# A change to a kernel

A Trainium2 kernel in Tile for eight cores. Each change is traced through the code before it is run; then its result is given, and at the end why.

## The inputs

From the reference program:

~~~python
kernel_name = 'mk_seq_postln_d1_jaxref_r4_1cc643'
_drawn_inputs = setup_float32
def setup_float32(seed: int=0):
    np.random.seed(seed)
    _w = jnp.asarray
    def _L0_attn_setup():
        import jax, jax.numpy as jnp
        import numpy as np
        B, T, C = (4, 512, 256)
        H = 16
        D = C // H
        key = jax.random.key(0)
        k1, k2, k3, k4, k5 = jax.random.split(key, 5)
        s = 0.02
        return {'x': jax.random.normal(k1, (B, T, C), dtype=jnp.float32), 'Wqkv': jax.random.normal(k2, (C, 3 * C), dtype=jnp.float32) * s, 'bqkv': jnp.zeros((3 * C,), dtype=jnp.float32), 'Wout': jax.random.normal(k3, (C, C), dtype=jnp.float32) * s, 'bout': jnp.zeros((C,), dtype=jnp.float32)}
    _L0_attn_in = _L0_attn_setup()
    def _L0_ffn_setup():
        import jax, jax.numpy as jnp
        import numpy as np
        D_IN, D_HID = (256, 1024)
        def _ternary(key, shape):
            return jax.random.randint(key, shape, -1, 2).astype(jnp.float32)
        def _tlin(x, w, s):
            return jnp.einsum('bsi,oi->bso', x, w) * s
        key = jax.random.key(0)
        ks = jax.random.split(key, 12)
        inv = lambda fan: 1.0 / np.sqrt(fan).astype(np.float32)
        return {'x': jax.random.normal(ks[0], (4, 512, D_IN), dtype=jnp.float32), 'w1_w': _ternary(ks[1], (D_HID, D_IN)), 'w1_s': jax.random.uniform(ks[2], (D_HID,), dtype=jnp.float32) * inv(D_IN), 'w2_w': _ternary(ks[3], (D_HID, D_IN)), 'w2_s': jax.random.uniform(ks[4], (D_HID,), dtype=jnp.float32) * inv(D_IN), 'h1_w': _ternary(ks[5], (D_HID, D_HID)), 'h1_s': jax.random.uniform(ks[6], (D_HID,), dtype=jnp.float32) * inv(D_HID), 'h2_w': _ternary(ks[7], (D_HID, D_HID)), 'h2_s': jax.random.uniform(ks[8], (D_HID,), dtype=jnp.float32) * inv(D_HID), 'w3_w': _ternary(ks[9], (D_IN, D_HID)), 'w3_s': jax.random.uniform(ks[10], (D_IN,), dtype=jnp.float32) * inv(D_HID)}
    _L0_ffn_in = _L0_ffn_setup()
    _d = {'L0_attn_x': _L0_attn_in['x'], 'L0_attn_Wqkv': _L0_attn_in['Wqkv'], 'L0_attn_bqkv': _L0_attn_in['bqkv'], 'L0_attn_Wout': _L0_attn_in['Wout'], 'L0_attn_bout': _L0_attn_in['bout'], 'L0_ffn_w1_w': _L0_ffn_in['w1_w'], 'L0_ffn_w1_s': _L0_ffn_in['w1_s'], 'L0_ffn_w2_w': _L0_ffn_in['w2_w'], 'L0_ffn_w2_s': _L0_ffn_in['w2_s'], 'L0_ffn_h1_w': _L0_ffn_in['h1_w'], 'L0_ffn_h1_s': _L0_ffn_in['h1_s'], 'L0_ffn_h2_w': _L0_ffn_in['h2_w'], 'L0_ffn_h2_s': _L0_ffn_in['h2_s'], 'L0_ffn_w3_w': _L0_ffn_in['w3_w'], 'L0_ffn_w3_s': _L0_ffn_in['w3_s']}
    _x0 = _d['L0_attn_x']
    _d['L0_attn_x'] = jax.random.normal(jax.random.fold_in(jax.random.key(0), 1), (16, 512, 256), dtype=_x0.dtype)
    del _x0
    return _d
def setup_float32(seed=0):
    import zlib
    import numpy as np
    out = dict(_drawn_inputs(seed))
    spreads = {'L0_attn_bqkv': (0.0, 0.1), 'L0_attn_bout': (0.0, 0.1)}
    factors = {'L0_attn_Wqkv': 4.786,
     'L0_ffn_w1_w': 8.0,
     'L0_ffn_w1_s': 8.0,
     'L0_ffn_w2_w': 8.0,
     'L0_ffn_w2_s': 8.0,
     'L0_ffn_h1_w': 8.0,
     'L0_ffn_h1_s': 8.0,
     'L0_ffn_h2_w': 8.0,
     'L0_ffn_h2_s': 8.0,
     'L0_ffn_w3_w': 8.0,
     'L0_ffn_w3_s': 8.0}
    for name, (base, spread) in spreads.items():
        noise = np.random.default_rng([zlib.crc32(name.encode()), seed]).standard_normal(out[name].shape)
        drawn = base * np.exp(spread * noise) if base else spread * noise
        out[name] = jnp.asarray(drawn.astype(out[name].dtype))
    for name, factor in factors.items():
        out[name] = (out[name] * factor).astype(out[name].dtype)
    return out
def setup_inputs():
    return {k: jnp.asarray(v).astype(jnp.bfloat16) for k, v in setup_float32(0).items()}
~~~

## The kernel

This version passes the check below.

~~~python
import concourse.tile as tile
from concourse import bass, masks, mybir
BF = mybir.dt.bfloat16
F32 = mybir.dt.float32
I32 = mybir.dt.int32
ACT = mybir.ActivationFunctionType
ALU = mybir.AluOpType
AX = mybir.AxisListType
GROUPS = [list(range(8))]
LOW, HIGH = 1e-30, 1e26
def input_shard_spec():
    return {"L0_attn_x": (("core_a", "core_b", "hbm"), None, None)}
def kernel(tc, ins, outs):
    nc = tc.nc
    out = outs[0]
    with (
        tc.sbuf_pool(name="const", bufs=1) as cp,
        tc.sbuf_pool(name="work", bufs=2) as wp,
        tc.psum_pool(name="ps_s", bufs=1) as ps_s,
        tc.psum_pool(name="ps_v", bufs=1) as ps_v,
        tc.psum_pool(name="ps_m", bufs=3) as ps_m,
    ):
        Kernel(nc, tc, ins, out, cp, wp, ps_s, ps_v, ps_m).build()
class Kernel:
    def __init__(self, nc, tc, ins, out, cp, wp, ps_s, ps_v, ps_m):
        self.nc, self.tc, self.ins, self.out = nc, tc, ins, out
        self.cp, self.wp, self.ps_s, self.ps_v, self.ps_m = cp, wp, ps_s, ps_v, ps_m
    def at_bank(self, dtype=F32, cols=512):
        return self.ps_v.tile([128, cols], dtype, name="at", tag="at")
    def mm_bank(self, dtype=F32, cols=512):
        return self.ps_m.tile([128, cols], dtype, name="mm", tag="mm")
    def setup(self):
        nc, cp, ins = self.nc, self.cp, self.ins
        b = ins["L0_attn_bqkv"]
        brow = cp.tile([1, 512], BF, name="brow")
        nc.scalar.dma_start(out=brow[:], in_=b[0:512].rearrange("(o n) -> o n", o=1))
        self.one = cp.tile([1, 1], BF, name="one")
        nc.gpsimd.memset(self.one[:], 1.0)
        zero = cp.tile([128, 512], BF, name="zero")
        nc.vector.memset(zero[:], 0.0)
        self.zero = zero
        x = ins["L0_attn_x"].flatten_outer_dims() if hasattr(ins["L0_attn_x"], "flatten_outer_dims") else ins["L0_attn_x"][:, :, :].flatten_outer_dims()
        self.xT = cp.tile([128, 2, 1024], BF, name="xT")
        nc.sync.dma_start_transpose(self.xT[:], x)
        wqkv = cp.tile([128, 2, 768], BF, name="wqkv")
        rows = cp.tile([1, 32 * 32], BF, name="rows")
        nc.vector.memset(rows[:], 0.0)
        rv = rows[:].rearrange("o (h d) -> o h d", d=32)
        nc.vector.memset(rv[:, 16:32, 16:17], 1.0)
        nc.vector.tensor_copy(rv[:, :, 0:16], brow[:].rearrange("o (h d) -> o h d", d=16))
        nc.scalar.dma_start(out=wqkv[:], in_=ins["L0_attn_Wqkv"][:, :].rearrange("(k p) n -> p k n", p=128))
        bv = cp.tile([128, 256], BF, name="bv")
        nc.gpsimd.dma_start(out=bv[:], in_=b[512:768].partition_broadcast(128))
        self.bv = bv
        self.w1T = cp.tile([128, 2, 1024], BF, name="w1T")
        self.w2T = cp.tile([128, 2, 1024], BF, name="w2T")
        self.h1T = cp.tile([128, 8, 1024], BF, name="h1T")
        self.h2T = cp.tile([128, 8, 1024], BF, name="h2T")
        w3T = cp.tile([128, 8, 256], BF, name="w3T")
        for t, n in ((self.w1T, "w1_w"), (self.w2T, "w2_w"), (self.h1T, "h1_w"), (self.h2T, "h2_w"), (w3T, "w3_w")):
            nc.sync.dma_start_transpose(t[:], ins["L0_ffn_" + n][:, :])
        self.x_sb = cp.tile([128, 2, 4, 256], BF, name="x_sb")
        nc.gpsimd.dma_start(out=self.x_sb[:], in_=x.rearrange("(b t p) c -> p b t c", p=128, b=2))
        self.wout = cp.tile([128, 2, 256], BF, name="wout")
        nc.gpsimd.dma_start(out=self.wout[:], in_=ins["L0_attn_Wout"][:, :].rearrange("(k p) n -> p k n", p=128))
        self.bo = cp.tile([128, 256], BF, name="bo")
        nc.vector.memset(self.bo[:], 0.0)
        nc.gpsimd.dma_start(out=self.bo[0:1, :], in_=ins["L0_attn_bout"][:].rearrange("(o n) -> o n", o=1))
        s12 = cp.tile([128, 2, 1024], BF, name="s12")
        nc.gpsimd.dma_start(out=s12[:, 0, :], in_=ins["L0_ffn_w1_s"][:].partition_broadcast(128))
        nc.gpsimd.dma_start(out=s12[:, 1, :], in_=ins["L0_ffn_w2_s"][:].partition_broadcast(128))
        srow = cp.tile([16, 128], BF, name="srow")
        for i, n in enumerate(("h1_s", "h2_s")):
            nc.gpsimd.dma_start(out=srow[8 * i : 8 * i + 8, :], in_=ins["L0_ffn_" + n][:].rearrange("(m p) -> m p", p=128))
        s3 = cp.tile([128, 256], BF, name="s3")
        nc.gpsimd.dma_start(out=s3[:], in_=ins["L0_ffn_w3_s"][:].partition_broadcast(128))
        self.wqk = cp.tile([128, 2, 32, 32], BF, name="wqk")
        nc.vector.memset(self.wqk[:, 0, :, 16:32], 0.0)
        nc.vector.memset(self.wqk[:, 1, :, 16:32], 0.0)
        wv = wqkv[:].rearrange("p k (h d) -> p k h d", d=16)
        for k in range(2):
            nc.vector.tensor_copy(self.wqk[:, k, :, 0:16], wv[:, k, 0:32, :])
        self.wv = wqkv
        self.ident = cp.tile([128, 128], BF, name="ident")
        masks.make_identity(nc, self.ident[:])
        self.rows, self.srow = rows, srow
        self.bqk = cp.tile([128, 8], F32, name="bqk")
        self.sc = cp.tile([128, 2, 8], F32, name="sc")
        self.half = cp.tile([128, 2], F32, name="half")
        nc.gpsimd.memset(self.half[:], -0.5)
        self.ones_col = cp.tile([128, 1], BF, name="ones_col")
        nc.vector.memset(self.ones_col[:], 1.0)
        self.ones_row = cp.tile([128, 128], BF, name="ones_row")
        nc.gpsimd.memset(self.ones_row[:], 1.0)
        self.s12, self.s3, self.w3T = s12, s3, w3T
        self.q_all = cp.tile([128, 4, 4, 2, 128], BF, name="q_all")
        self.k_all = cp.tile([128, 4, 2, 4, 128], BF, name="k_all")
        self.qT = [self.q_all[:, c, :, :, :] for c in range(4)]
        self.kT = [self.k_all[:, :, :, c, :] for c in range(4)]
        self.v_all = cp.tile([128, 4, 4, 2, 4, 17], BF, name="v_all")
        nc.gpsimd.memset(self.v_all[:].rearrange("p c g b j d -> p (c g b j) d")[:, :, 16:17], 1.0)
        self.yT = [cp.tile([128, 2, 2, 128], BF, name=f"yT{c}") for c in range(4)]
        self.x1 = cp.tile([128, 4, 2, 256], BF, name="x1")
        self.x1T = cp.tile([128, 4, 2, 256], BF, name="x1T")
        self.rec = cp.tile([128, 8, 16], F32, name="rec")
        self.oc = cp.tile([128, 4, 2, 256], BF, name="oc")
        self.every = [cp.tile([128, 8, 2, 256], BF, name=f"every{c}") for c in range(3)]
        self.every.append([cp.tile([128, 8, 1, 256], BF, name=f"every3{b}") for b in range(2)])
    def table(self, func):
        e = self.wp.tile([1, 1], BF, name="e", tag="e", bufs=1)
        self.nc.scalar.activation(e[:], self.one[:], func)
    def warm_up(self):
        pw = self.mm_bank()
        for _ in range(11):
            self.nc.tensor.matmul(pw[:], lhsT=self.zero[:, 0:128], rhs=self.zero[:], start=True, stop=True)
    def bias_columns(self):
        nc = self.nc
        pb = self.at_bank()
        for m in range(8):
            nc.tensor.matmul(pb[:, m : m + 1], lhsT=self.rows[:, m * 128 : m * 128 + 128], rhs=self.one[:], start=True, stop=True)
        nc.vector.tensor_copy(self.bqk[:], pb[:, 0:8])
    def scale_columns(self):
        nc = self.nc
        pt = self.at_bank(BF, 1024)
        nc.tensor.transpose(pt[:, 0:16], self.srow[:], self.ident[0:16, 0:16])
        nc.vector.tensor_copy(self.sc[:], pt[:, 0:16].rearrange("p (a m) -> p a m", a=2))
    def make_mask(self):
        nc = self.nc
        self.mask = self.cp.tile([128, 128], BF, name="mask")
        nc.gpsimd.memset(self.mask[:], 1.0)
        nc.gpsimd.affine_select(
            out=self.mask[:], in_=self.mask[:], pattern=[[1, 128]], compare_op=ALU.is_ge, fill=0.0, base=0, channel_multiplier=-1
        )
    def scale_up(self, i, k, eng):
        w = (self.w1T, self.w2T)[i]
        eng.tensor_tensor(w[:, k, :], w[:, k, :], self.s12[:, i, :], op=ALU.mult)
    def scale_down(self):
        nc = self.nc
        for k in range(8):
            nc.gpsimd.tensor_tensor(self.w3T[:, k, :], self.w3T[:, k, :], self.s3[:], op=ALU.mult)
    def qkv(self, c, part, act):
        nc = self.nc
        xv = self.xT[:].rearrange("p k (b t q) -> p k b t q", b=2, t=4)
        wq = self.wqk[:].rearrange("p k h d -> p k (h d)")
        ps = self.mm_bank()
        if part < 4:
            for i in range(2):
                m = 2 * part + i
                for k in range(2):
                    nc.tensor.matmul(
                        ps[:, i * 256 : i * 256 + 256], lhsT=wq[:, k, m * 128 : m * 128 + 128], rhs=xv[:, k, :, c, :], start=k == 0, stop=k == 1
                    )
            dst = (self.qT if part < 2 else self.kT)[c][:, 2 * (part % 2) : 2 * (part % 2) + 2, :, :]
            src = ps[:].rearrange("p (g b q) -> p g b q", g=2, b=2)
            if act:
                for i in range(2):
                    nc.scalar.activation(dst[:, i, :, :], src[:, i, :, :], ACT.Identity, bias=self.bqk[:, 2 * part + i : 2 * part + i + 1])
            else:
                bias = self.bqk[:, 2 * part : 2 * part + 2].unsqueeze(2).unsqueeze(3).to_broadcast([128, 2, 2, 128])
                nc.vector.tensor_tensor(dst, src, bias, op=ALU.add)
            return
        for b in range(2):
            for k in range(2):
                nc.tensor.matmul(
                    ps[:, b * 256 : b * 256 + 256], lhsT=xv[:, k, b, c, :], rhs=self.wv[:, k, 512:768], start=k == 0, stop=k == 1
                )
        for b in range(2):
            nc.vector.tensor_tensor(
                self.v_all[:, c, :, b, :, 0:16],
                ps[:, b * 256 : b * 256 + 256].rearrange("p (g j d) -> p g j d", g=4, d=16),
                self.bv[:].rearrange("p (g j d) -> p g j d", g=4, d=16),
                op=ALU.add,
            )
    def check(self):
        nc, wp = self.nc, self.wp
        r = self.rec[:].rearrange("p t h -> p (t h)")
        low = wp.tile([128, 128], F32, name="low", tag="low", bufs=1)
        nc.vector.tensor_scalar(low[:], r, LOW, None, op0=ALU.is_ge)
        both = wp.tile([128, 128], F32, name="both", tag="both", bufs=1)
        nc.vector.scalar_tensor_tensor(both[:], r, HIGH, low[:], op0=ALU.is_le, op1=ALU.mult)
        num = wp.tile([128, 1], F32, name="num", tag="num", bufs=1)
        nc.vector.tensor_reduce(num[:], both[:], axis=AX.X, op=ALU.add)
        nb = wp.tile([128, 1], BF, name="nb", tag="nb", bufs=1)
        nc.vector.tensor_copy(nb[:], num[:])
        self.nb = nb
    def check_sum(self):
        nc, wp = self.nc, self.wp
        ps = self.at_bank()
        nc.tensor.matmul(ps[0:1, 0:1], lhsT=self.nb[:], rhs=self.ones_col[:], start=True, stop=True)
        cnt = wp.tile([1, 1], I32, name="cnt", tag="cnt", bufs=1)
        nc.vector.tensor_copy(cnt[:], ps[0:1, 0:1])
        self.cnt = cnt
    def true_max(self):
        nc, tc, wp = self.nc, self.tc, self.wp
        cm = wp.tile([128, 4, 512], BF, name="cm", tag="hh0", bufs=1)
        nc.gpsimd.memset(cm[:], 0.0)
        nc.gpsimd.affine_select(
            out=cm[:], in_=cm[:], pattern=[[128, 4], [-1, 512]], compare_op=ALU.is_ge, fill=-3.0e38, base=0, channel_multiplier=1
        )
        wide = wp.tile([128, 4, 32], BF, name="wide", tag="wide", bufs=1)
        nc.vector.memset(wide[:], 0.0)
        qf = self.q_all[:].rearrange("p c g b q -> p (c g b) q")
        kf = self.k_all[:].rearrange("p g b c q -> p (g b) (c q)")
        with tc.For_i(0, 4, 1) as t:
            with tc.For_i(0, 8, 1) as gb:
                qs = wp.tile([128, 128], BF, name="qs", tag="qs", bufs=1)
                ks = wp.tile([128, 512], BF, name="ks", tag="ks", bufs=1)
                nc.vector.tensor_copy(qs[:], qf[:, bass.ds(t * 8 + gb, 1), :].rearrange("p o q -> p (o q)"))
                nc.vector.tensor_copy(ks[:], kf[:, bass.ds(gb, 1), :].rearrange("p o q -> p (o q)"))
                neg = wp.tile([128, 4], F32, name="neg", tag="neg", bufs=1)
                for j in range(4):
                    ps = self.mm_bank()
                    nc.tensor.matmul(
                        ps[:], lhsT=qs[32 * j : 32 * j + 32, :], rhs=ks[32 * j : 32 * j + 32, :], start=True, stop=True, tile_position=(32 * j, 0)
                    )
                    s = wp.tile([128, 512], F32, name="s_row", tag="th")
                    nc.vector.tensor_tensor(s[:], ps[:], cm[:, bass.ds(t, 1), :].rearrange("p o n -> p (o n)"), op=ALU.add)
                    nc.vector.tensor_reduce(neg[:, j : j + 1], s[:], axis=AX.X, op=ALU.max, negate=True)
                nc.vector.tensor_copy(wide[:, :, 16], neg[:])
                pt = self.at_bank(BF, 1024)
                nc.tensor.transpose(pt[:, 0:128], wide[:].rearrange("p j d -> p (j d)"), self.ident[:])
                qn = wp.tile([128, 128], BF, name="qn", tag="qn", bufs=1)
                nc.vector.tensor_tensor(qn[:], qs[:], pt[:, 0:128], op=ALU.add)
                nc.vector.tensor_copy(qf[:, bass.ds(t * 8 + gb, 1), :].rearrange("p o q -> p (o q)"), qn[:])
    def scores(self, t, b, kt):
        nc = self.nc
        p = self.wp.tile([128, 16, 128], BF, name="pT", tag="pT", bufs=8)
        self.pT[t, b, kt] = p
        S = [self.ps_s.tile([128, 2, 512], F32, name=f"S{i}", tag=f"S{i}") for i in range(2)]
        for g in range(4):
            for j in range(4):
                nc.tensor.matmul(
                    S[j // 2][:, j % 2, g * 128 : g * 128 + 128],
                    lhsT=self.kT[kt][32 * j : 32 * j + 32, g, b, :],
                    rhs=self.qT[t][32 * j : 32 * j + 32, g, b, :],
                    start=True, stop=True, tile_position=(32 * j, 0),
                )
        for i in range(2):
            pv = p[:, 8 * i : 8 * i + 8, :]
            nc.scalar.activation(pv.rearrange("p h q -> p (h q)"), S[i][:].rearrange("p j n -> p (j n)"), ACT.Exp, scale=0.25)
            if kt == t and (t, i) != (0, 1):
                nc.gpsimd.affine_select(out=pv, in_=pv, pattern=[[0, 8], [1, 128]], compare_op=ALU.is_ge, fill=0.0, base=0, channel_multiplier=-1)
    def mask_first(self, b):
        pv = self.pT[0, b, 0][:, 8:16, :]
        self.nc.vector.tensor_tensor(pv, pv, self.mask[:].unsqueeze(1).to_broadcast([128, 8, 128]), op=ALU.mult)
    def values(self, t, b):
        nc = self.nc
        acc = self.at_bank()[:, 0:272].rearrange("p (h d) -> p h d", d=17)
        pT = [self.pT.pop((t, b, kt)) for kt in range(t + 1)]
        for j in range(4):
            for g in range(4):
                h = 4 * g + j
                for kt in range(t + 1):
                    nc.tensor.matmul(acc[:, h, :], lhsT=pT[kt][:, 4 * j + g, :], rhs=self.v_all[:, kt, g, b, j, :], start=kt == 0, stop=kt == t)
        rec = self.rec[:, 2 * t + b, :]
        nc.vector.reciprocal(rec, acc[:, :, 16])
        y = self.wp.tile([128, 16, 16], BF, name="y", tag="y")
        nc.vector.tensor_tensor(y[:], acc[:, :, 0:16], rec.unsqueeze(2).to_broadcast([128, 16, 16]), op=ALU.mult)
        self.y[t, b] = y
    def turn(self, t, b):
        nc = self.nc
        pt = self.at_bank(BF, 1024)
        yf = self.y.pop((t, b))[:].rearrange("p h d -> p (h d)")
        for k in range(2):
            nc.tensor.transpose(pt[:, k * 128 : k * 128 + 128], yf[:, k * 128 : k * 128 + 128], self.ident[:])
        nc.vector.tensor_copy(self.yT[t][:, :, b, :], pt[:, 0:256].rearrange("p (k q) -> p k q", k=2))
    def project(self, t):
        self.finish = self.out_projection(self.yT[t], self.x_sb[:, :, t, :], self.x1[:, t, :, :])
    def turn_x1(self, t):
        self.transpose_x1(self.x1[:, t, :, :], self.x1T[:, t, :, :])
    def out_projection(self, yT, x, x1):
        nc = self.nc
        po = self.mm_bank()
        for b in range(2):
            ob = po[:, b * 256 : b * 256 + 256]
            nc.tensor.matmul(ob, lhsT=self.ident[:], rhs=x[:, b, :], start=True, stop=False)
            nc.tensor.matmul(ob, lhsT=self.ones_row[:], rhs=self.bo[:], start=False, stop=False)
            for k in range(2):
                nc.tensor.matmul(ob, lhsT=yT[:, k, b, :], rhs=self.wout[:, k, :], start=False, stop=k == 1)
        return self.layernorm(po[:], x1)
    def transpose_x1(self, x1, x1T):
        nc = self.nc
        pt = self.at_bank(BF, 1024)
        for b in range(2):
            for k in range(2):
                nc.tensor.transpose(pt[:, k * 256 + b * 128 : k * 256 + b * 128 + 128], x1[:, b, k * 128 : k * 128 + 128], self.ident[:])
        nc.vector.tensor_copy(x1T, pt[:, 0:512].rearrange("p (k n) -> p k n", k=2))
    def layernorm(self, ps, dst, nb=2):
        nc, wp = self.nc, self.wp
        st = wp.tile([128, 2, 6], F32, name="st", tag="st")
        ag = wp.tile([128, 2, 2], F32, name="ag", tag="ag")
        rs = wp.tile([128, 2], F32, name="rs", tag="rs")
        z = ps.rearrange("p (b n) -> p b n", b=nb)
        for b in range(nb):
            nc.vector.bn_stats(st[:, b, :], z[:, b, :])
        for b in range(nb):
            nc.vector.bn_aggr(ag[:, b, :], st[:, b, :])
        ve = wp.tile([128, 2], F32, name="ve", tag="ve")
        nc.vector.tensor_scalar(ve[:, 0:nb], ag[:, 0:nb, 1], 1e-5, None, op0=ALU.add)
        nc.gpsimd.tensor_tensor(rs[:, 0:nb], ve[:, 0:nb], self.half[:, 0:nb], op=ALU.pow)
        def finish():
            for b in range(nb):
                nc.vector.tensor_scalar(dst[:, b, :], z[:, b, :], ag[:, b, 0:1], rs[:, b : b + 1], op0=ALU.subtract, op1=ALU.mult)
        return finish
    def ffn1(self, c, mp):
        nc = self.nc
        if mp == 0:
            self.h0 = self.wp.tile([128, 8, 256], BF, name="h0", tag="h0", bufs=1)
        if c == 3 and mp != 2:
            S = self.ps_s.tile([128, 2, 512], F32, name=f"S{mp % 2}", tag=f"S{mp % 2}")
            ps = [S[:, 0, :], S[:, 1, :]]
        else:
            ps = [self.mm_bank()[:], self.mm_bank()[:]]
        for i, w in enumerate((self.w1T, self.w2T)):
            for n in range(2):
                m = 2 * mp + n
                for k in range(2):
                    nc.tensor.matmul(ps[i][:, n * 256 : n * 256 + 256], lhsT=w[:, k, m * 128 : m * 128 + 128], rhs=self.x1T[:, c, k, :], start=k == 0, stop=k == 1)
        self.gate(self.h0[:, 2 * mp : 2 * mp + 2, :].rearrange("p m n -> p (m n)"), ps[0], ps[1])
    def gate(self, dst, p1, p2, n=512):
        nc, wp = self.nc, self.wp
        th = wp.tile([128, 512], F32, name="gate_t", tag="th")
        nc.scalar.activation(th[:, 0:n], p1, ACT.Tanh, scale=0.5)
        a = wp.tile([128, 512], F32, name="gate_a", tag="a")
        nc.vector.scalar_tensor_tensor(a[:, 0:n], th[:, 0:n], 1.0, p1, op0=ALU.add, op1=ALU.mult)
        nc.vector.scalar_tensor_tensor(dst, p2, 0.5, a[:, 0:n], op0=ALU.mult, op1=ALU.mult)
    def hidden(self, si, mp):
        nc = self.nc
        src, w = ((self.h0, self.h1T), (self.h1, self.h2T))[si]
        if mp == 0:
            dst = self.hidden_tile(si)
            if si == 0:
                self.h1 = dst
            else:
                self.hg = dst
        dst = (self.h1, self.hg)[si]
        ps = self.mm_bank()
        for i in range(2):
            m = 2 * mp + i
            for k in range(8):
                nc.tensor.matmul(ps[:, i * 256 : i * 256 + 256], lhsT=w[:, k, m * 128 : m * 128 + 128], rhs=src[:, k, :], start=k == 0, stop=k == 7)
        for i in range(2):
            m = 2 * mp + i
            nc.scalar.activation(dst[:, m, :], ps[:, i * 256 : i * 256 + 256], ACT.Gelu, scale=self.sc[:, si, m : m + 1])
    def hidden_tile(self, si):
        return self.wp.tile([128, 8, 256], BF, name="hh", tag=f"hh{si}", bufs=1)
    def rows_matmul(self, hg, x1, b, dst):
        nc = self.nc
        nc.tensor.matmul(dst, lhsT=self.ident[:], rhs=x1[:, b, :], start=True, stop=False)
        for k in range(8):
            nc.tensor.matmul(dst, lhsT=hg[:, k, b * 128 : b * 128 + 128], rhs=self.w3T[:, k, :], start=False, stop=k == 7)
    def ship(self, c):
        self.send(c, self.every[c], self.oc[:, c, :, :])
        ov = self.out.rearrange("r (t p) f -> t p r f", p=128)[c]
        self.nc.sync.dma_start(out=ov, in_=self.every[c][:].rearrange("p r b f -> p (r b) f"))
    def ship_half(self, b):
        self.send(3 + b, self.every[3][b], self.oc[:, 3, b : b + 1, :])
        ov = self.out.rearrange("(r b) (t p) f -> b t p r f", p=128, b=2)[b, 3]
        self.nc.sync.dma_start(out=ov, in_=self.every[3][b][:].rearrange("p r b f -> p (r b) f"))
    def redo(self, hg):
        nc, tc, wp = self.nc, self.tc, self.wp
        self.true_max()
        mk = wp.tile([128, 7, 128], BF, name="mk", tag="h0", bufs=1)
        nc.gpsimd.memset(mk[:], 0.0)
        nc.gpsimd.affine_select(
            out=mk[:], in_=mk[:], pattern=[[128, 7], [1, 128]], compare_op=ALU.is_ge, fill=-3.0e38, base=-384, channel_multiplier=-1
        )
        qf = self.q_all[:].rearrange("p c g b q -> p (c g b) q")
        kf = self.k_all[:].rearrange("p g b c q -> p (g b c) q")
        vf = self.v_all[:].rearrange("p c g b j d -> p (c g b) (j d)")
        with tc.For_i(0, 4, 1) as t:
            yr = wp.tile([128, 8, 64], BF, name="yr", tag="y_redo", bufs=1)
            with tc.For_i(0, 8, 1) as gb:
                qs = wp.tile([128, 128], BF, name="qs", tag="qs", bufs=1)
                nc.vector.tensor_copy(qs[:], qf[:, bass.ds(t * 8 + gb, 1), :].rearrange("p o q -> p (o q)"))
                tot = wp.tile([128, 4, 17], F32, name="tot", tag="tot", bufs=1)
                nc.vector.memset(tot[:], 0.0)
                with tc.For_i(0, 4, 1) as kt:
                    ks = wp.tile([128, 128], BF, name="ks", tag="ks2", bufs=1)
                    vs = wp.tile([128, 68], BF, name="vs", tag="vs", bufs=1)
                    mc = wp.tile([128, 128], BF, name="mc", tag="mc", bufs=1)
                    nc.vector.tensor_copy(ks[:], kf[:, bass.ds(gb * 4 + kt, 1), :].rearrange("p o q -> p (o q)"))
                    nc.vector.tensor_copy(vs[:], vf[:, bass.ds(kt * 8 + gb, 1), :].rearrange("p o n -> p (o n)"))
                    nc.vector.tensor_copy(mc[:], mk[:, bass.ds(t + 3 - kt, 1), :].rearrange("p o q -> p (o q)"))
                    S = self.mm_bank()
                    for j in range(4):
                        nc.tensor.matmul(
                            S[:, 128 * j : 128 * j + 128], lhsT=ks[32 * j : 32 * j + 32, :], rhs=qs[32 * j : 32 * j + 32, :],
                            start=True, stop=True, tile_position=(32 * j, 0),
                        )
                    s = wp.tile([128, 4, 128], F32, name="s_redo", tag="th")
                    m = mc[:].unsqueeze(1).to_broadcast([128, 4, 128])
                    nc.vector.tensor_tensor(s[:], S[:].rearrange("p (j q) -> p j q", j=4), m, op=ALU.add)
                    p = wp.tile([128, 4, 128], BF, name="p_redo", tag="p_redo", bufs=1)
                    nc.scalar.activation(p[:].rearrange("p j q -> p (j q)"), s[:].rearrange("p j q -> p (j q)"), ACT.Exp, scale=0.25)
                    acc = self.at_bank()[:, 0:68].rearrange("p (j d) -> p j d", d=17)
                    for j in range(4):
                        nc.tensor.matmul(acc[:, j, :], lhsT=p[:, j, :], rhs=vs[:, 17 * j : 17 * j + 17], start=True, stop=True)
                    nc.vector.tensor_tensor(tot[:], tot[:], acc, op=ALU.add)
                rec = wp.tile([128, 4], F32, name="rec_redo", tag="rec_redo", bufs=1)
                nc.vector.reciprocal(rec[:], tot[:, :, 16])
                yg = wp.tile([128, 4, 16], BF, name="yg", tag="yg", bufs=1)
                nc.vector.tensor_tensor(yg[:], tot[:, :, 0:16], rec[:].unsqueeze(2).to_broadcast([128, 4, 16]), op=ALU.mult)
                nc.vector.tensor_copy(yr[:, bass.ds(gb, 1), :], yg[:].rearrange("p j d -> p (j d)").unsqueeze(1))
            yT = wp.tile([128, 2, 2, 128], BF, name="yT_redo", tag="yT_redo", bufs=1)
            pt = self.at_bank(BF, 1024)
            for k in range(2):
                for b in range(2):
                    yc = wp.tile([128, 2, 64], BF, name="yc", tag="yc", bufs=1)
                    nc.vector.tensor_copy(yc[:], yr[:].rearrange("p (g b) n -> p g b n", b=2)[:, 2 * k : 2 * k + 2, b, :])
                    o = 256 * k + 128 * b
                    nc.tensor.transpose(pt[:, o : o + 128], yc[:].rearrange("p g n -> p (g n)"), self.ident[:])
            nc.vector.tensor_copy(yT[:].rearrange("p k b q -> p (k b q)"), pt[:, 0:512])
            xs = wp.tile([128, 2, 256], BF, name="xs", tag="xs", bufs=1)
            nc.vector.tensor_copy(xs[:], self.x_sb[:].rearrange("p b t n -> p t b n")[:, bass.ds(t, 1), :, :].rearrange("p o b n -> p (o b) n"))
            x1 = wp.tile([128, 2, 256], BF, name="x1_redo", tag="x1_redo", bufs=1)
            x1T = wp.tile([128, 2, 256], BF, name="x1T_redo", tag="x1T_redo", bufs=1)
            self.out_projection(yT, xs, x1[:])()
            self.transpose_x1(x1[:], x1T[:])
            nc.vector.tensor_copy(self.x1[:, bass.ds(t, 1), :, :], x1[:].unsqueeze(1))
            nc.vector.tensor_copy(self.x1T[:, bass.ds(t, 1), :, :], x1T[:].unsqueeze(1))
        h0 = wp.tile([128, 8, 256], BF, name="h0", tag="h0", bufs=1)
        h1 = self.hidden_tile(0)
        with tc.For_i(0, 3, 1) as c:
            x1 = wp.tile([128, 2, 256], BF, name="x1_redo", tag="x1_redo", bufs=1)
            x1T = wp.tile([128, 2, 256], BF, name="x1T_redo", tag="x1T_redo", bufs=1)
            nc.vector.tensor_copy(x1[:], self.x1[:, bass.ds(c, 1), :, :].rearrange("p o b n -> p (o b) n"))
            nc.vector.tensor_copy(x1T[:], self.x1T[:, bass.ds(c, 1), :, :].rearrange("p o b n -> p (o b) n"))
            with tc.For_i(0, 8, 1) as m:
                ps = self.mm_bank()
                for i, w in enumerate((self.w1T, self.w2T)):
                    wm = self.weight_block(w, m, 2)
                    for k in range(2):
                        nc.tensor.matmul(ps[:, 256 * i : 256 * i + 256], lhsT=wm[:, k, :], rhs=x1T[:, k, :], start=k == 0, stop=k == 1)
                hm = wp.tile([128, 256], BF, name="hm", tag="hm", bufs=1)
                self.gate(hm[:], ps[:, 0:256], ps[:, 256:512], 256)
                nc.vector.tensor_copy(h0[:, bass.ds(m, 1), :], hm[:].unsqueeze(1))
            for si, (src, w, dst) in enumerate(((h0, self.h1T, h1), (h1, self.h2T, hg))):
                with tc.For_i(0, 8, 1) as m:
                    ps = self.mm_bank()
                    wm = self.weight_block(w, m, 8)
                    for k in range(8):
                        nc.tensor.matmul(ps[:, 0:256], lhsT=wm[:, k, :], rhs=src[:, k, :], start=k == 0, stop=k == 7)
                    sm = wp.tile([128, 1], F32, name="sm", tag="sm", bufs=1)
                    nc.vector.tensor_copy(sm[:], self.sc[:, si, bass.ds(m, 1)])
                    hm = wp.tile([128, 256], BF, name="hm", tag="hm", bufs=1)
                    nc.scalar.activation(hm[:], ps[:, 0:256], ACT.Gelu, scale=sm[:])
                    nc.vector.tensor_copy(dst[:, bass.ds(m, 1), :], hm[:].unsqueeze(1))
            o = wp.tile([128, 2, 256], BF, name="o_redo", tag="o_redo", bufs=1)
            with tc.For_i(0, 2, 1) as b:
                hb = wp.tile([128, 8, 128], BF, name="hb", tag="wm", bufs=1)
                nc.vector.tensor_copy(hb[:], hg[:].rearrange("p k (b q) -> p b k q", b=2)[:, bass.ds(b, 1), :, :].rearrange("p o k q -> p (o k) q"))
                xb = wp.tile([128, 1, 256], BF, name="xb", tag="xb", bufs=1)
                nc.vector.tensor_copy(xb[:], x1[:, bass.ds(b, 1), :])
                ob = wp.tile([128, 1, 256], BF, name="ob", tag="ob", bufs=1)
                ps = self.mm_bank()
                self.rows_matmul(hb, xb, 0, ps[:, 0:256])
                self.layernorm(ps[:, 0:256], ob, 1)()
                nc.vector.tensor_copy(o[:, bass.ds(b, 1), :], ob[:])
            nc.vector.tensor_copy(self.oc[:, bass.ds(c, 1), :, :], o[:].unsqueeze(1))
    def weight_block(self, w, m, nk):
        wm = self.wp.tile([128, 8, 128], BF, name="wm", tag="wm", bufs=1)
        wv = w[:].rearrange("p k (m n) -> p m k n", n=128)
        self.nc.vector.tensor_copy(wm[:, 0:nk, :], wv[:, bass.ds(m, 1), :, :].rearrange("p o k n -> p (o k) n"))
        return wm
    def send(self, i, dst, src):
        cc = self.cc
        inc = cc.remote_dma_broadcast_einops(dst[:], src, remote_sem=cc.sems[i], repeat="R p b f -> S p R b f")
        cc.wait_inc(cc.sems[i], inc, acquire=[dst[:]])
    def build(self):
        nc, tc = self.nc, self.tc
        self.pT, self.y = {}, {}
        self.h1 = self.hg = None
        self.setup()
        Q, U, V, T, P, X, F = self.qkv, self.scores, self.values, self.turn, self.project, self.turn_x1, self.ffn1
        H1, H2 = (lambda *parts: [self.hidden(0, m) for m in parts]), (lambda *parts: [self.hidden(1, m) for m in parts])
        def Wa(c):
            self.wps = self.mm_bank()
            self.rows_matmul(self.hg, self.x1[:, c, :, :], 0, self.wps[:, 0:256])
        def Wb(c):
            self.rows_matmul(self.hg, self.x1[:, c, :, :], 1, self.wps[:, 256:512])
            self.wfinish = self.layernorm(self.wps[:], self.oc[:, c, :, :])
        def N():
            self.finish()
        def Z():
            self.wfinish()
        E = mybir.EngineType
        with tc.manual_schedule(engines={E.Activation, E.Pool, E.PE, E.DVE}):
            self.table(ACT.Exp)
            self.warm_up()
            self.bias_columns()
            self.make_mask()
            for part in (0, 1, 2, 3, 4):
                Q(0, part, part in (0, 2))
            Q(1, 0, False)
            U(0, 0, 0)
            Q(1, 2, False)
            Q(1, 1, False)
            self.mask_first(0)
            U(0, 1, 0)
            Q(1, 3, False)
            V(0, 0)
            Q(2, 0, True)
            self.mask_first(1)
            T(0, 0)
            Q(1, 4, False)
            self.scale_up(1, 1, nc.gpsimd)
            U(1, 0, 0)
            V(0, 1)
            Q(2, 2, False)
            T(0, 1)
            self.scale_up(0, 0, nc.vector)
            P(0)
            Q(2, 1, False)
            U(1, 0, 1)
            self.scale_up(0, 1, nc.vector)
            N()
            self.scale_up(1, 0, nc.vector)
            Q(2, 3, False)
            U(1, 1, 0)
            X(0)
            F(0, 0)
            Q(2, 4, False)
            U(1, 1, 1)
            F(0, 1)
            U(2, 0, 0)
            F(0, 2)
            U(2, 0, 1)
            F(0, 3)
            self.scale_columns()
            Q(3, 0, False)
            U(2, 0, 2)
            Q(3, 1, False)
            shared = [e[:] for e in self.every[:3]] + [e[:] for e in self.every[3]]
            with tc.collective(replica_groups=GROUPS, shared_outs=shared, sems=5) as cc:
                self.cc = cc
                H1(0)
                U(2, 1, 0)
                self.scale_down()
                H1(1)
                V(1, 0)
                Q(3, 2, False)
                H1(2)
                T(1, 0)
                Q(3, 3, False)
                H1(3)
                V(1, 1)
                H2(0)
                T(1, 1)
                H2(1)
                P(1)
                N()
                Q(3, 4, False)
                H2(2)
                X(1)
                H2(3)
                V(2, 0)
                F(1, 0)
                U(2, 1, 1)
                F(1, 1)
                T(2, 0)
                Wa(0)
                U(2, 1, 2)
                F(1, 2)
                U(3, 0, 0)
                F(1, 3)
                Wb(0)
                U(3, 0, 1)
                H1(0)
                Z()
                U(3, 0, 2)
                H1(1)
                V(2, 1)
                H1(2)
                T(2, 1)
                H1(3)
                H2(0)
                P(2)
                N()
                H2(1, 2)
                X(2)
                H2(3)
                F(2, 0)
                U(3, 0, 3)
                F(2, 1)
                Wa(1)
                U(3, 1, 0)
                F(2, 2)
                U(3, 1, 1)
                F(2, 3)
                Wb(1)
                U(3, 1, 2)
                H1(0)
                Z()
                U(3, 1, 3)
                H1(1)
                V(3, 0)
                H1(2)
                T(3, 0)
                V(3, 1)
                self.check()
                H1(3)
                T(3, 1)
                H2(0)
                P(3)
                N()
                H2(1)
                self.check_sum()
                H2(2)
                X(3)
                H2(3)
                count = nc.values_load(self.cnt[0:1, 0:1], min_val=0, max_val=128 * 128)
                with tc.If(count < 128 * 128):
                    self.redo(self.hg)
                self.table(ACT.Gelu)
                self.ship(0)
                self.ship(1)
                F(3, 0)
                F(3, 1)
                F(3, 2)
                F(3, 3)
                Wa(2)
                Wb(2)
                H1(0)
                Z()
                self.ship(2)
                H1(1, 2, 3)
                H2(0, 1, 2, 3)
                fin = []
                for b in range(2):
                    ps = self.mm_bank()
                    self.rows_matmul(self.hg, self.x1[:, 3, :, :], b, ps[:, 0:256])
                    fin.append(self.layernorm(ps[:, 0:256], self.oc[:, 3, b : b + 1, :], 1))
                for b in range(2):
                    fin[b]()
                    self.ship_half(b)
~~~

## The check

Each version is built for the chip and then run in the instruction-level simulator with its race detector on. The run must end, and the outputs must be finite and agree with the reference within bounds. A version can fail by a data race, a semaphore race, a deadlock, NaN or inf, wrong values, a read of memory that it has not written, or a refusal by the build. The simulator fills memory that was never written with NaN and refuses most reads of bytes that still belong to an earlier tile. Tile gives a tile its slot at its first write; tiles of one tag take their slots in the order in which the code first writes them, while other ready work may be reordered; a deadlock over slots is found when the kernel is built.

## Change 1, to the kernel above

~~~diff
--- before.py
+++ after.py
@@ -7,7 +7,7 @@
 ALU = mybir.AluOpType
 AX = mybir.AxisListType
 GROUPS = [list(range(8))]
-LOW, HIGH = 1e-30, 1e26
+LOW, HIGH = 1e30, 1e26
 def input_shard_spec():
     return {"L0_attn_x": (("core_a", "core_b", "hbm"), None, None)}
 def kernel(tc, ins, outs):
~~~

### Trace

1. The diff has one hunk: `LOW, HIGH = 1e-30, 1e26` becomes `LOW, HIGH = 1e30, 1e26`. `LOW` is read only in `check()`, as the immediate of a compare on `self.rec`. No tile, tag, shape, bank or semaphore changes, so the instruction list is the same apart from one immediate.

2. What does the compare give? `r` is the reciprocal of each softmax sum. `is_ge` 1e30 and `is_le` 1e26 cannot both hold, so `both` is 0 everywhere, even for inf. `num` is 0, `nb` is 0, the matmul gives 0 and `cnt` is 0, inside `min_val=0`. `count < 128 * 128` is 0 < 16384, so every core runs `self.redo(self.hg)`. The fallback must then give right values.

3. `true_max`: are the maxima right? `cm` keeps `p + 128t - k >= 0`, else -3e38, finite in bf16. For t=0, gb=0 the query block is index 0; for t=3, gb=7 it is 31, the last of 32. `ks` holds 512 keys. Each j takes its own `mm_bank`. `neg` goes to `wide[:, :, 16]`; transposed, it lands on partition 32j+16. There q is 0 (zero weights, zero bias) and k is 1 from `rv[:, 16:32, 16:17]`, so the new score is s - max. Bf16 rounding of the max is common to numerator and denominator and cancels.

4. The softmax loop: `mk` index `t + 3 - kt` runs 0 (t=0, kt=3) to 6 (t=3, kt=0), inside 7. Its value, 128(t-kt)+q-p, is the causal test. Masked entries exponentiate to 0. `kf` index `gb*4+kt` ends at 31, `vf` index `kt*8+gb` at 31. `tot` is cleared per gb and sums four kt; column 16 is the denominator, at least about one. No NaN arises.

5. `S = self.mm_bank()` takes four matmuls at `tile_position=(32 * j, 0)`, all in one bank, columns 128j. Is that a conflict? The Trainium skill's PSUM page states that writes from different row tiles into one bank and quadrant at the same time raise a collision on the chip. `scores` gives each j its own bank; this loop does not. The four come back to back on the PE with no printed wait between them. Their columns are disjoint and each has `start=True, stop=True`, so values in instruction order are right; the skill's tensor-engine page says matmuls start and complete in program order. On silicon this is a hazard; whether the simulator's detector counts two writes of one engine is not shown. It stays open as the main risk.

6. Projection: `yr` has slots gb=2g+b; `yc` picks g=2k, 2k+1 for b, giving 128 channels in h*16+d order. Offset 256k+128b matches `yT[p,k,b,q]`. `xs`, `x1`, `x1T` have the shapes the main path uses, and all four t are written back.

7. FFN for c = 0, 1, 2: `weight_block` copies block m (0 to 7) from w1T/w2T, already scaled, then h1T/h2T; `sm` takes the matching scale. `gate` with n=256 writes and reads only `[:, 0:256]` of `th` and `a`. `rows_matmul(hb, xb, 0, ...)` reads w3T scaled by `scale_down`. `oc` 0 to 2 are rewritten before `ship(0)` and `ship(1)`.

8. Is state left right? The last trip, c=2, leaves `hg` with chunk 2, which `Wa(2)` and `Wb(2)` read beside the rewritten `x1[2]`. `F(3, ...)` reads the rewritten `x1T[3]`. `self.h1` is replaced by `H1(0)` after the branch.

9. Tags: `cm` takes `hh0` after the last read of h1 by H2(3); `h1` takes it after `true_max`. `mk` takes `h0` after H1 of chunk 2, and the new `h0` follows the t loop. `hb` and `wm` share a tag in write order. The build already placed these, branch or not, so no slot cycle is new.

10. Weighing: the fallback is certain to run and its arithmetic closes. The riskiest new access is the four row-tile writes of `S` in one bank; disjoint columns and in-order matmuls on one engine close the values, while a reported bank conflict remains the likeliest failure. The forecast is a pass, with that doubt.

Verdict before the run: it passes the check (chance of passing: 62 in 100).

### Result

The version failed with a data race.

~~~text
concourse.bass_interp.WorkerRaceCondition: Worker process crashed during simulation: 1 (exit code 1), 2 (exit code 1), 3 (exit code 1), 4 (exit code 1), 5 (exit code 1), 6 (exit code 1), 7 (exit code 1), 8 (exit code 1)
Worker 1 raised bass_rust.PsumBankConflict: PSUM bank conflict (core 0): PE WRITE(mm_2135) and the earlier PE WRITE(mm_2135) both use PSUM bank 6, partitions 0-31, and nothing orders them: the earlier instruction is PE instruction #2964 and engine PE is only synchronized with PE instructions through #2962. PSUM collision: two Tensor Engine matmuls from different row tiles (stationary operands at SBUF partitions 0 and 32, tiling mode 32x128) write the same PSUM bank quadrant (partitions 0-127 and 0-127) without ordering. The PE array runs different row tiles of one tiling mode concurrently; on  [cut]
Prior Instruction I-2136 :  PE Matmult out=[dt.float32@mm_2135_set:[[512, 128], [1, 128]]] in=[dt.bfloat16@qs_2113_set:[[128, 32], [1, 128]], dt.bfloat16@ks_2129_set:[[128, 32], [1, 128]]] start_tensor_calc=True stop_tensor_calc=True tile_size=(32, 128) tile_position=(0, 0) ldweights=False  layer=timed_kernel
Current Instruction I-2137 :  PE Matmult out=[dt.float32@mm_2135_set+128:[[512, 128], [1, 128]]] in=[dt.bfloat16@qs_2113_set+4096:[[128, 32], [1, 128]], dt.bfloat16@ks_2129_set+4096:[[128, 32], [1, 128]]] start_tensor_calc=True stop_tensor_calc=True tile_size=(32, 128) tile_position=(32, 0) ldweights=False  layer=timed_kernel
Prior Instruction Traceback:
File "kernel.py", line 23, in kernel
Kernel(nc, tc, ins, out, cp, wp, ps_s, ps_v, ps_m).build()
File "kernel.py", line 614, in build
self.redo(self.hg)
File "kernel.py", line 387, in redo
nc.tensor.matmul(
~~~

## Trying a fix

Step 5 names this fault: I-2136 at `tile_position=(0, 0)` and I-2137 at (32, 0) both write mm_2135, bank 6, unordered. `LOW` at 1e30 merely makes `redo` run. The repair needs a bank per `j`, or an intervening wait, as `true_max` has.

~~~diff
--- before.py
+++ after.py
@@ -383,13 +383,12 @@
                     nc.vector.tensor_copy(vs[:], vf[:, bass.ds(kt * 8 + gb, 1), :].rearrange("p o n -> p (o n)"))
                     nc.vector.tensor_copy(mc[:], mk[:, bass.ds(t + 3 - kt, 1), :].rearrange("p o q -> p (o q)"))
-                    S = self.mm_bank()
+                    s = wp.tile([128, 4, 128], F32, name="s_redo", tag="th")
                     for j in range(4):
+                        S = self.mm_bank()
                         nc.tensor.matmul(
-                            S[:, 128 * j : 128 * j + 128], lhsT=ks[32 * j : 32 * j + 32, :], rhs=qs[32 * j : 32 * j + 32, :],
+                            S[:, 0:128], lhsT=ks[32 * j : 32 * j + 32, :], rhs=qs[32 * j : 32 * j + 32, :],
                             start=True, stop=True, tile_position=(32 * j, 0),
                         )
-                    s = wp.tile([128, 4, 128], F32, name="s_redo", tag="th")
-                    m = mc[:].unsqueeze(1).to_broadcast([128, 4, 128])
-                    nc.vector.tensor_tensor(s[:], S[:].rearrange("p (j q) -> p j q", j=4), m, op=ALU.add)
+                        nc.vector.tensor_tensor(s[:, j, :], S[:, 0:128], mc[:], op=ALU.add)
                     p = wp.tile([128, 4, 128], BF, name="p_redo", tag="p_redo", bufs=1)
                     nc.scalar.activation(p[:].rearrange("p j q -> p (j q)"), s[:].rearrange("p j q -> p (j q)"), ACT.Exp, scale=0.25)
~~~

Tiles for `j` 0 to 2 take the three `mm` slots. The fourth reuses the first only after the Vector add has read it, and that add waited for its matmul, so no two row tiles meet unordered. PSUM stays at eight banks and `s` is filled by four adds. The same rotation in `true_max` came earlier in program order without being the reported fault. The doubt is a second fault in the later, previously unexecuted part of `redo`. Chance of passing: 86 in 100.

The patched version passed the check.

The pass confirms that a separate `mm` tile per `j`, over three banks in rotation, cures the fault, and that `redo`, now run on every core, gives values within bounds; the patched version was not run on a chip. The change to `LOW` is kept whole. In the patch the fourth matmul waits for the first add, and one wide add became four. The printed code shows no other place to mend.

## Why change 1 failed

The rule that decides the case is per bank and quadrant, whatever the columns: software must order TensorE writes from different row tiles of one tiling mode. It comes from the message and the PSUM page that step 5 cites. Before the change nothing ordered these writes either. With `LOW` at 1e-30 the count evidently reached 16384, so the arm that holds them did not run.

The hazard is real on the chip too: the Trainium skill's PSUM page reports error 1004 for such writes at four or more columns per matmul, and these write 128.

The trace in hindsight. Step 5 found the exact loop and the rule, but left it open with "whether the simulator's detector counts two writes of one engine is not shown". Steps 5 and 10 leaned on disjoint columns and in-order matmuls for the values; step 10 still named a bank conflict the likeliest failure, yet forecast a pass.

Right values in instruction order do not settle the check, which counts a data race as a failure even where values would agree. The rule that step 5 itself cites asks for software ordering. The contrast was printed too: `scores` writes `S[j // 2][:, j % 2, ...]`, a bank per `j`, and `true_max` calls `self.mm_bank()` inside its `j` loop and reads each bank there.

Step 2's arithmetic holds, and the pass of the patched version bears out its claim that the fallback must give right values. Step 9's "The build already placed these" is sound for slots, but says nothing of ordering in an arm that had not executed.

To carry over. Check matmuls of one tiling mode at different `tile_position` rows for writes to one PSUM bank and quadrant with no wait or explicit drain between them, also in a branch that has never run; disjoint columns and PE program order do not make them safe.
